# Replacing the split float32r expert matmuls with plain fp32 matmuls, and removing the weight and row splitting stages on the Activation, Pool and Vector engines

A Trainium2 kernel in raw Bass, reviewed for correctness before it was run.

## The reference

~~~python
import numpy as np
import jax
import jax.numpy as jnp
def _softmax(x, axis=-1):
    return jax.nn.softmax(x, axis=axis)
def _gelu(x):
    return jax.nn.gelu(x, approximate=True)
def _silu(x):
    return jax.nn.silu(x)
def _sigmoid(x):
    return jax.nn.sigmoid(x)
def _layernorm(x, axis=-1, eps=1e-05):
    m = jnp.mean(x, axis=axis, keepdims=True)
    v = jnp.var(x, axis=axis, keepdims=True)
    return (x - m) / jnp.sqrt(v + eps)
def _scatter_add(tgt, idx, src, axis=0):
    return tgt.at[idx].add(src)
def _segment_sum(src, seg, n):
    return jax.ops.segment_sum(src, seg, n)
kernel_name = 'mk_flamingo_gated_d1_seqx_r8_f60df6'
def setup_inputs(seed: int=0):
    np.random.seed(seed)
    _w = jnp.asarray
    def _rec_inputs():
        import jax
        import jax.numpy as jnp
        _rk = jax.random.key(seed)
        x = -0.0003929 + 0.9999 * jax.random.normal(jax.random.fold_in(_rk, 1), (16, 100, 128), jnp.float32)
        _lenS = 100 - jax.random.randint(jax.random.fold_in(_rk, 7), (16,), 0, max(1, 100 // 4) + 1, jnp.int32)
        _lenS2 = 1444 - jax.random.randint(jax.random.fold_in(_rk, 8), (16,), 0, max(1, 1444 // 4) + 1, jnp.int32)
        _ctx_1024P = jax.random.normal(jax.random.fold_in(_rk, 11), (16, 16, 128), jnp.float32)
        _ctx_1024c = jax.random.dirichlet(jax.random.fold_in(_rk, 511), 0.3 * jnp.ones((16,), jnp.float32), (16, 1444))
        _ctx_1024t = jnp.einsum('bsk,bkd->bsd', _ctx_1024c, _ctx_1024P)
        _ctx_1024t = _ctx_1024t * jax.lax.rsqrt(jnp.mean(jnp.square(_ctx_1024t)) + 1e-12) * 0.953939
        ctx_1024 = 2.81802e-05 + 1.00001 * (_ctx_1024t + 0.3 * jax.random.normal(jax.random.fold_in(_rk, 611), (16, 1444, 128), jnp.float32))
        _validS = jnp.arange(100)[None, :] < _lenS[:, None]
        _validS2 = jnp.arange(1444)[None, :] < _lenS2[:, None]
        _causal = jnp.tril(jnp.ones((100, 100), dtype=bool))
        mask_BxS2_fk0 = jnp.where(jnp.broadcast_to(_validS2[:, :], (16, 1444)), 0.0, 1.0).astype(jnp.float32)
        _g = jax.random.normal(jax.random.fold_in(_rk, 9001), (2, 1), jnp.float32)
        _g = jnp.sign(_g) * jnp.maximum(jnp.abs(_g), 1.0) + (_g == 0) * 1.0
        g_xattn = _g[0]
        g_ffn = _g[1]
        return (x, ctx_1024, mask_BxS2_fk0, g_xattn, g_ffn)
    x, ctx_1024, mask_BxS2_fk0, g_xattn, g_ffn = _rec_inputs()
    def _L0_xattn_setup():
        import jax, jax.numpy as jnp
        import numpy as np
        B, LQ, LK, D = (8, 256, 256, 128)
        key = jax.random.key(seed)
        k1, k2, k3, k4, k5 = jax.random.split(key, 5)
        inp = jax.random.normal(k1, (B, LQ, D), dtype=jnp.float32)
        memory = jax.random.normal(k2, (B, LK, D), dtype=jnp.float32)
        mask = (jax.random.uniform(k3, (B, LK)) < 0.15).astype(jnp.float32)
        w_input = jax.random.uniform(k4, (1, D), dtype=jnp.float32, minval=-1.0 / np.sqrt(D), maxval=1.0 / np.sqrt(D))
        dot_scale = jax.random.uniform(k5, (D,), dtype=jnp.float32, minval=0.0, maxval=1.0 / np.sqrt(D))
        return {'input': inp, 'memory': memory, 'mask': mask, 'w_input': w_input, 'dot_scale': dot_scale}
    _L0_xattn_all = _L0_xattn_setup()
    _L0_xattn_in = {k: v for k, v in _L0_xattn_all.items() if k in ('w_input', 'dot_scale')}
    del _L0_xattn_all
    def _L0_ffn_setup():
        import jax, jax.numpy as jnp
        import numpy as np
        B, S, D, F, E, TOPK = (4, 256, 128, 512, 8, 2)
        def _moe_forward(x, W_router, W_gate, W_up, W_down):
            logits = jnp.einsum('bsd,ed->bse', x, W_router)
            probs = jax.nn.softmax(logits, axis=-1)
            gates, indices = jax.lax.top_k(probs, TOPK)
            gates = gates / jnp.sum(gates, axis=-1, keepdims=True)
            weights = jnp.sum(gates[..., None] * jax.nn.one_hot(indices, E, dtype=x.dtype), axis=-2)
            weights_e = jnp.moveaxis(weights, -1, 0)
            def body(acc, params):
                wg, wu, wd, wt = params
                gate = jax.nn.silu(jnp.einsum('bsd,fd->bsf', x, wg))
                up = jnp.einsum('bsd,fd->bsf', x, wu)
                y = jnp.einsum('bsf,df->bsd', gate * up, wd)
                return (acc + wt[..., None] * y, None)
            out, _ = jax.lax.scan(body, jnp.zeros_like(x), (W_gate, W_up, W_down, weights_e))
            return out
        key = jax.random.key(seed)
        k1, k2, k3, k4, k5 = jax.random.split(key, 5)
        x = jax.random.normal(k1, (B, S, D), dtype=jnp.float32)
        W_router = jax.random.normal(k2, (E, D), dtype=jnp.float32) / np.sqrt(D)
        W_gate = jax.random.normal(k3, (E, F, D), dtype=jnp.float32) / np.sqrt(D)
        W_up = jax.random.normal(k4, (E, F, D), dtype=jnp.float32) / np.sqrt(D)
        W_down = jax.random.normal(k5, (E, D, F), dtype=jnp.float32) / np.sqrt(F)
        return {'x': x, 'W_router': W_router, 'W_gate': W_gate, 'W_up': W_up, 'W_down': W_down}
    _L0_ffn_all = _L0_ffn_setup()
    _L0_ffn_in = {k: v for k, v in _L0_ffn_all.items() if k in ('W_router', 'W_gate', 'W_up', 'W_down')}
    del _L0_ffn_all
    return {'x': x, 'ctx_1024': ctx_1024, 'mask_BxS2_fk0': mask_BxS2_fk0, 'g_xattn': g_xattn, 'g_ffn': g_ffn, 'L0_xattn_w_input': _L0_xattn_in['w_input'], 'L0_xattn_dot_scale': _L0_xattn_in['dot_scale'], 'L0_ffn_W_router': _L0_ffn_in['W_router'], 'L0_ffn_W_gate': _L0_ffn_in['W_gate'], 'L0_ffn_W_up': _L0_ffn_in['W_up'], 'L0_ffn_W_down': _L0_ffn_in['W_down']}
def reference(x, ctx_1024, mask_BxS2_fk0, g_xattn, g_ffn, L0_xattn_w_input, L0_xattn_dot_scale, L0_ffn_W_router, L0_ffn_W_gate, L0_ffn_W_up, L0_ffn_W_down):
    import jax
    import jax.numpy as jnp
    def _L0_xattn_ref(input, memory, mask, w_input, dot_scale):
        import jax, jax.numpy as jnp
        import numpy as np
        B, LQ, LK, D = (8, 256, 256, 128)
        input_dot = jnp.einsum('bqd,od->bqo', input, w_input)
        cross_dot = jnp.einsum('bqd,bkd->bqk', input * dot_scale, memory)
        att = input_dot + cross_dot - 1e+30 * mask[:, None, :]
        weight_one = jax.nn.softmax(att, axis=-1)
        output_one = jnp.einsum('bqk,bkd->bqd', weight_one, memory)
        return output_one
    def _L0_ffn_ref(x, W_router, W_gate, W_up, W_down):
        import jax, jax.numpy as jnp
        import numpy as np
        B, S, D, F, E, TOPK = (4, 256, 128, 512, 8, 2)
        def _moe_forward(x, W_router, W_gate, W_up, W_down):
            logits = jnp.einsum('bsd,ed->bse', x, W_router)
            probs = jax.nn.softmax(logits, axis=-1)
            gates, indices = jax.lax.top_k(probs, TOPK)
            gates = gates / jnp.sum(gates, axis=-1, keepdims=True)
            weights = jnp.sum(gates[..., None] * jax.nn.one_hot(indices, E, dtype=x.dtype), axis=-2)
            weights_e = jnp.moveaxis(weights, -1, 0)
            def body(acc, params):
                wg, wu, wd, wt = params
                gate = jax.nn.silu(jnp.einsum('bsd,fd->bsf', x, wg))
                up = jnp.einsum('bsd,fd->bsf', x, wu)
                y = jnp.einsum('bsf,df->bsd', gate * up, wd)
                return (acc + wt[..., None] * y, None)
            out, _ = jax.lax.scan(body, jnp.zeros_like(x), (W_gate, W_up, W_down, weights_e))
            return out
        return _moe_forward(x, W_router, W_gate, W_up, W_down)
    x = x + jnp.tanh(g_xattn[0]) * _L0_xattn_ref(_layernorm(x, axis=-1), ctx_1024, mask_BxS2_fk0, L0_xattn_w_input, L0_xattn_dot_scale)
    x = x + jnp.tanh(g_ffn[0]) * _L0_ffn_ref(_layernorm(x, axis=-1), L0_ffn_W_router, L0_ffn_W_gate, L0_ffn_W_up, L0_ffn_W_down)
    return x
_drawn_inputs = setup_inputs
def setup_inputs(seed=0):
    import zlib
    import numpy as np
    out = dict(_drawn_inputs(seed))
    spreads = {}
    factors = {}
    for name, (base, spread) in spreads.items():
        noise = np.random.default_rng([zlib.crc32(name.encode()), seed]).standard_normal(out[name].shape)
        drawn = base * np.exp(spread * noise) if base else spread * noise
        out[name] = jnp.asarray(drawn.astype(out[name].dtype))
    for name, factor in factors.items():
        out[name] = (out[name] * factor).astype(out[name].dtype)
    return out
~~~

## The kernel before

This version passed the check below.

Parts that the change does not touch are left out, as marked.

~~~python
from contextlib import ExitStack
import concourse.bass as bass
from concourse import mybir
ALU = mybir.AluOpType
ACT = mybir.ActivationFunctionType
F32 = mybir.dt.float32
F32R = mybir.dt.float32r
I32 = mybir.dt.int32
U32 = mybir.dt.uint32
X = mybir.AxisListType.X
P = 128
CHUNKS = 12
GROUPS = 3
GROUP = CHUNKS // GROUPS
RING = 4
LAG = 3
NEG = -1e30
LOWEST = -3.0e38
EPS = 1e-5
EULER = 2.718281828459045
def key_order(keys):
    full, extra = divmod(keys, CHUNKS)
# ... lines 23 to 25 left out
PARTS = [(0, 4), (4, 8), (8, 11), (11, 14), (14, 16)]
EARLY_PART = 2
EARLY = 10
REGION = 1728
def build(nc, x, ctx, mask, g_xattn, g_ffn, w_input, dot_scale, w_router, w_experts, out):
    B, Q, D = x.shape
    K = ctx.shape[1]
    E = w_router.shape[1]
    W = w_experts.shape[1]
    F = W // 3 // E
    FC = F // P
    UP, DOWN = E * F, 2 * E * F
    WC, DC = DOWN // B, E * F // B
# ... lines 39 to 43 left out
    TOKENS = B * Q
    LAST = len(PARTS) - 1
    SURE = PARTS[EARLY_PART][1] * Q
    T = (2 * TOKENS + E * (P - 1)) // P
    ROW = D + 2
    DUMMY = E * REGION
    LATE = T - EARLY
    LOOP, LOOP_END = 3 * RING, T - RING
    assert REGION >= TOKENS + P and REGION >= (TOKENS + P - 1) // P * P
    assert EARLY * P <= 2 * SURE - E * (P - 1) + P - 1 and PARTS[-1][1] == B
    FLAT = TOKENS * D // P
    CUTS = 4
    CUT = FLAT // CUTS
    assert (LOOP_END - LOOP) % RING == 0 and EARLY < LOOP
    mask_scaled = nc.dram_tensor("mask_scaled", [B, K], F32).ap()
    slots = nc.dram_tensor("slots", [DUMMY + P, ROW], F32).ap()
    x2 = nc.dram_tensor("x2", [TOKENS, D], F32).ap()
    results = nc.dram_tensor("results", [2 * TOKENS + RING * P, D], F32).ap()
    with ExitStack() as stack:
        def sb(name, shape, dt=F32):
            return stack.enter_context(nc.sbuf_tensor(name, shape, dt))
        def sem(name):
            return stack.enter_context(nc.semaphore(name))
        psum = stack.enter_context(nc.psum_tensor("psum", [P, 8, 512], F32))
# ... lines 68 to 73 left out
        hidT_ps = psum[:, 4, :]
        rowT_ps = psum[:, 5, 0:P]
        y_ps = psum[:, 7, 0:D]
        identity = sb("identity", [P, P])
        x_all = sb("x_all", [Q, B, D])
        maskb = sb("maskb", [Q, 2, K])
        wi_col = sb("wi_col", [P, 1])
        ds_col = sb("ds_col", [P, 1])
        gates_in = sb("gates_in", [P, 2])
        tanh_g = sb("tanh_g", [P, 2])
        wr_sb = sb("wr_sb", [P, E])
        w_raw = sb("w_raw", [P, 2, WC])
        w_hi = sb("w_hi", [P, DOWN], F32R)
        w_lo = sb("w_lo", [P, DOWN], F32R)
        w_down = sb("w_down", [P, E * F])
        ctx_sb = sb("ctx_sb", [P, RING, CHUNKS, D])
        ctxT = sb("ctxT", [P, K])
        scores = sb("scores", [P, K])
        probs = sb("probs", [P, K])
        probsT = sb("probsT", [P, CHUNKS, Q])
        stats1 = sb("stats1", [Q, 2, 6])
        mv1 = sb("mv1", [Q, B, 2])
        var1 = sb("var1", [Q, B])
# ... lines 97 to 114 left out
        N = max(b1 - b0 for b0, b1 in PARTS)
# ... lines 116 to 158 left out
        tile_at = sb("tile_at", [Q, LATE])
        tile_expert = sb("tile_expert", [Q, T], I32)
        tile_row = sb("tile_row", [Q, T], I32)
        tail_row = sb("tail_row", [Q, E], I32)
        row_in = sb("row_in", [P, RING, ROW])
        dest = sb("dest", [P, RING], U32)
        spare_i = sb("spare_i", [P, RING], I32)
        spare = sb("spare", [P, RING])
        pair_i = sb("pair_i", [Q, B, 2], I32)
        rowT_hi = sb("rowT_hi", [P, 2, P], F32R)
        rowT_lo = sb("rowT_lo", [P, 2, P], F32R)
        hidT = sb("hidT", [P, 2, F])
        y_sb = sb("y_sb", [P, RING, D])
        ctx_flat = ctx_sb[:, :, :, :].rearrange("p r c d -> p (r c d)")
        x2_sb, first_sb, second_sb = (ctx_flat[:, m * FLAT:(m + 1) * FLAT] for m in range(3))
        mask_rows = scores[0:B, :]
        silu = [probs[:, n * F:(n + 1) * F] for n in range(2)]
        hidden = [scores[:, n * F:(n + 1) * F] for n in range(2)]
        X_GROUPS = [(0, 1), (1, 4), (4, 8), (8, 12), (12, 16)]
        x_loaded = [sem(f"x_loaded{g}") for g in range(len(X_GROUPS))]
        scale_loaded = sem("scale_loaded")
        small_loaded = sem("small_loaded")
        mask_raw = sem("mask_raw")
        mask_scaled_done = sem("mask_scaled_done")
        mask_stored = sem("mask_stored")
        mask_loaded = [sem(f"mask_loaded{s}") for s in range(2)]
        ctx_loaded = [sem(f"ctx_loaded{s}") for s in range(RING)]
        w_loaded = [sem(f"w_loaded{s}") for s in range(2)]
        down_loaded = sem("down_loaded")
        w_hi_done = sem("w_hi_done")
        w_lo_done = sem("w_lo_done")
        setup = sem("setup")
        identity_done = sem("identity_done")
        empty_done = sem("empty_done")
        empty_stored = sem("empty_stored")
        tables_done = sem("tables_done")
        tanh_done = sem("tanh_done")
        stats1_done = sem("stats1_done")
        mv1_done = sem("mv1_done")
        var1_done = sem("var1_done")
# ... lines 199 to 233 left out
        rank_done = sem("rank_done")
        placed = sem("placed")
        early_ready = sem("early_ready")
        late_ready = sem("late_ready")
        scattered = [sem(f"scattered{late}") for late in range(2)]
        all_stored = sem("all_stored")
        tails_stored = sem("tails_stored")
        row_loaded = [sem(f"row_loaded{s}") for s in range(RING)]
        rowT_raw = sem("rowT_raw")
        rowT_hi_done = sem("rowT_hi_done")
        rowT_lo_done = sem("rowT_lo_done")
        gate_up_raw = sem("gate_up_raw")
        silu_done = sem("silu_done")
        hidden_done = sem("hidden_done")
        dest_done = sem("dest_done")
        hidT_raw = sem("hidT_raw")
        hidT_done = sem("hidT_done")
        y_raw = sem("y_raw")
        y_done = sem("y_done")
        y_stored = [sem(f"y_stored{s}") for s in range(RING)]
# ... lines 254 to 257 left out
        out_stored = sem("out_stored")
        def wait(eng, semaphore, value):
            if not isinstance(value, int) or value > 0:
                eng.wait_ge(semaphore, value)
        def apart(eng):
            eng.nop(nofuse=True)
        def over_tiles(eng, step, after=None):
            for n in range(LOOP):
# ... lines 266 to 277 left out
        def _(sp):
# ... lines 279 to 281 left out
            def load_ctx(b):
                s = b % RING
                sp.dma_start(ctx_sb[0:full, s, :, :],
                             ctx[b, 0:full * CHUNKS, :].rearrange("(p c) d -> p c d", c=CHUNKS)).then_inc(ctx_loaded[s], 16)
                sp.dma_start(ctx_sb[full:full + 1, s, 0:extra, :],
                             ctx[b, full * CHUNKS:K, :].rearrange("(p c) d -> p c d", p=1)).then_inc(ctx_loaded[s], 16)
            def load_mask(b):
                sp.dma_start(maskb[:, b % 2, :], mask_scaled[b, :].partition_broadcast(Q)).then_inc(mask_loaded[b % 2], 16)
            def load_weights(b):
                wait(sp, w_lo_done, b - 1)
                sp.dma_start(w_raw[:, b % 2, :], w_experts[:, b * WC:(b + 1) * WC]).then_inc(w_loaded[b % 2], 16)
            def load_down(m):
                at, n = m * E * F // 4, E * F // 4
                sp.dma_start(w_down[:, at:at + n], w_experts[:, DOWN + at:DOWN + at + n]).then_inc(down_loaded, 16)
            def store_x2(b0, b1):
                sp.wait_ge(x2_done, b1)
                sp.dma_start(x2[b0 * Q:b1 * Q, :].rearrange("(b q) d -> q b d", q=Q),
                             x_all[:, b0:b1, :]).then_inc(x2_stored, 16)
            sp.dma_start(mask_rows, mask).then_inc(mask_raw, 16)
            load_x(0)
# ... lines 302 to 329 left out
            def load_rows(i, k):
                n = i * RING + k
                if k == EARLY:
                    sp.wait_ge(tails_stored, 16 * E)
                    sp.wait_ge(empty_stored, 16)
                    sp.wait_ge(scattered[1], 16 * 2 * (B - PARTS[EARLY_PART][1]))
                wait(sp, hidden_done, n - RING + 1)
                at = sp.value_load(tile_row[0:1, bass.ds(n, 1)], min_val=0, max_val=DUMMY)
                sp.dma_start(row_in[:, k % RING, :], slots[bass.ds(at, P), :]).then_inc(row_loaded[k % RING], 16)
            def clear_tail(e):
                at = sp.value_load(tail_row[0:1, e:e + 1], min_val=0, max_val=DUMMY)
                sp.dma_start(slots[bass.ds(at, P), :], empty[:, :]).then_inc(tails_stored, 16)
            sp.wait_ge(early_ready, 1)
            sp.wait_ge(scattered[0], 16 * 2 * PARTS[EARLY_PART][1])
# ... lines 344 to 371 left out
        def _(pool):
            made = [0]
            def link(ins):
                made[0] += 1
                ins.then_inc(setup, 1)
                pool.wait_ge(setup, made[0])
            def root1(b0, b1):
                pool.wait_ge(mv1_done, b1)
                apart(pool)
                nc.gpsimd.tensor_scalar(var1[:, b0:b1], mv1[:, b0:b1, 1], EPS, None, ALU.add).then_inc(var1_done, b1 - b0)
                pool.wait_ge(var1_done, b1)
                nc.gpsimd.tensor_tensor(rstd1[:, b0:b1], var1[:, b0:b1], power[:, 0:b1 - b0], ALU.pow).then_inc(rstd1_done, b1 - b0)
            def root2(b):
                s = b % 2
                pool.wait_ge(mv2_done, b + 1)
                apart(pool)
                nc.gpsimd.tensor_scalar(var2[:, s:s + 1], mv2[:, s, 1:2], EPS, None, ALU.add).then_inc(var2_done, 1)
                pool.wait_ge(var2_done, b + 1)
                nc.gpsimd.tensor_tensor(rstd2[:, s:s + 1], var2[:, s:s + 1], power[:, 0:1], ALU.pow).then_inc(rstd2_done, 1)
            def tables():
# ... lines 392 to 415 left out
            def normalise1(b):
                s = b % 2
                pool.wait_ge(rstd1_done, b + 1)
                wait(pool, qT_raw, b - 1)
                nc.gpsimd.tensor_scalar(xn[:, s, :], x_all[:, b, :], mv1[:, b, 0:1], rstd1[:, b:b + 1],
                                        ALU.subtract, ALU.mult).then_inc(xn_done, 1)
            def normalise2(b):
                s = b % 2
                pool.wait_ge(rstd2_done, b + 1)
                nc.gpsimd.tensor_scalar(pair_rows[:, b, :, 0:D], x_all[:, b, :].unsqueeze(1).to_broadcast([Q, 2, D]),
                                        mv2[:, s, 0:1], rstd2[:, s:s + 1], ALU.subtract, ALU.mult).then_inc(xn2_done, 1)
            def split_weights(b):
                pool.wait_ge(w_hi_done, b + 1)
                apart(pool)
                nc.gpsimd.tensor_tensor(w_lo[:, b * WC:(b + 1) * WC], w_raw[:, b % 2, :],
                                        w_hi[:, b * WC:(b + 1) * WC].bitcast(F32), ALU.subtract).then_inc(w_lo_done, 1)
            counted = [0]
            def chain(ins):
                counted[0] += 1
                ins.then_inc(gate_step, 1)
                pool.wait_ge(gate_step, counted[0])
            def gates(p):
                b0, b1 = PARTS[p]
                n = b1 - b0
                pool.wait_ge(gap_done, p + 1)
                if p == 0:
                    pool.wait_ge(tanh_done, 1)
                chain(nc.gpsimd.tensor_tensor(ratio[:, 0:n], euler[:, 0:n], gap[:, 0:n], ALU.pow))
                chain(nc.gpsimd.tensor_scalar(den[:, 0:n], ratio[:, 0:n], 1.0, None, ALU.add))
# ... lines 445 to 447 left out
                nc.gpsimd.tensor_tensor(pair_rows[:, b0:b1, 1, D], gate1[:, 0:n], ratio[:, 0:n], ALU.mult).then_inc(gates_done, 1)
                pool.wait_ge(gates_done, p + 1)
            def scatter(b):
                for j in range(2):
                    nc.gpsimd.indirect_dma_start(slots, bass.IndirectOffsetOnAxis(ap=slot_i[:, j, b:b + 1], axis=0),
                                                 pair_rows[:, b, j, :], None).then_inc(scattered[b >= PARTS[EARLY_PART][1]], 16)
            nc.gpsimd.memset(power[:, :], -0.5)
# ... lines 455 to 464 left out
            SCATTERS = {7: (0, 1), 8: (1, 2), 9: (2, 3), 10: (3, 4), 11: (4, 6), 12: (6, 7), 13: (7, 8), 14: (8, 10), 15: (10, 11)}
            for b in range(B + 1):
                if b >= 2:
                    root2(b - 2)
                    normalise2(b - 2)
                if b in (7, 11, 14):
                    pool.wait_ge(placed, {7: 1, 11: 2, 14: 3}[b])
                for t in range(*SCATTERS.get(b, (0, 0))):
                    scatter(t)
                if b < B:
                    split_weights(b)
                if b == 2 or b == 6 or b == 10:
                    root1(b + 2, b + 6)
                if b + 2 < B:
                    normalise1(b + 2)
                if b in (5, 9, 12, 15):
                    gates({5: 0, 9: 1, 12: 2, 15: 3}[b])
            root2(B - 1)
            normalise2(B - 1)
            pool.wait_ge(placed, 4)
            for t in range(11, 14):
                scatter(t)
            def scatter_result(i, k):
                n = i * RING + k
                s = k % RING
                pool.wait_ge(y_done, n + 1)
                pool.wait_ge(dest_done, n + 1)
                apart(pool)
                nc.gpsimd.indirect_dma_start(results, bass.IndirectOffsetOnAxis(ap=dest[:, s:s + 1], axis=0),
                                             y_sb[:, s, :], None).then_inc(y_stored[s], 16)
            for n in range(LOOP):
                if n == 1:
                    gates(LAST)
                if n == 2:
                    pool.wait_ge(placed, LAST + 1)
                    scatter(14)
                    scatter(15)
                scatter_result(0, n)
            with pool.Fori(0, (LOOP_END - LOOP) // RING) as i:
                for k in range(LOOP, LOOP + RING):
                    scatter_result(i, k)
# ... lines 506 to 508 left out
        def _(act):
            act.dma_start(wi_col[:, :], w_input.rearrange("o d -> d o")).then_inc(scale_loaded, 16)
            act.dma_start(ds_col[:, :], dot_scale.rearrange("(d o) -> d o", o=1)).then_inc(scale_loaded, 16)
            act.dma_start(gates_in[:, 0:1], g_xattn.partition_broadcast(P)).then_inc(small_loaded, 16)
            act.dma_start(gates_in[:, 1:2], g_ffn.partition_broadcast(P)).then_inc(small_loaded, 16)
            act.dma_start(wr_sb[:, :], w_router).then_inc(small_loaded, 16)
            def evict_ctxT(b, g):
                act.wait_ge(ctxT_raw, b * GROUPS + g + 1)
                at, end = group_start[g], group_start[g + 1]
                nc.scalar.activation(ctxT[:, at:end], ring_ps[g][:, 0:end - at],
                                     ACT.Identity, bias=wi_col[:, 0:1], scale=ds_col[:, 0:1]).then_inc(ctxT_act, 1)
            def copy_qT(b):
                act.wait_ge(qT_raw, b + 1)
                nc.scalar.activation(qT[:, b % 2, :], ring_ps[0][:, GROUP * Q:GROUP * Q + Q], ACT.Copy).then_inc(qT_done, 1)
            def copy_probsT(b, g):
                act.wait_ge(probsT_raw, b * GROUPS + g + 1)
                n = rows[g * GROUP]
                nc.scalar.activation(probsT[0:n, g * GROUP:(g + 1) * GROUP, :],
                                     ring_ps[g][0:n, 0:GROUP * Q].rearrange("p (c q) -> p c q", c=GROUP),
                                     ACT.Copy).then_inc(probsT_done, 1)
            def copy_xn2T(b):
                act.wait_ge(xn2T_raw, b + 1)
                nc.scalar.activation(xn2T[:, :], router_ps[:, 0:Q], ACT.Copy).then_inc(xn2T_done, 1)
            def round_weights(b):
                act.wait_ge(w_loaded[b % 2], 16 * (b // 2 + 1))
                apart(act)
                nc.scalar.activation(w_hi[:, b * WC:(b + 1) * WC], w_raw[:, b % 2, :], ACT.Copy).then_inc(w_hi_done, 1)
            def step(b):
                if 0 <= b - 1 < B:
                    if b + 1 < B:
                        act.wait_ge(probsT_raw, (b - 1) * GROUPS + 1)
                        copy_qT(b + 1)
                    for g in range(GROUPS):
                        copy_probsT(b - 1, g)
                elif b == 0:
                    copy_qT(1)
                if b + 1 < B:
                    evict_ctxT(b + 1, 0)
                    evict_ctxT(b + 1, 1)
                if 0 <= b - 2 < B:
                    copy_xn2T(b - 2)
                if b < B:
                    round_weights(b)
                    act.wait_ge(negmax_done, b + 1)
                    nc.scalar.activation(probs[0:Q, :], scores[0:Q, :], ACT.Exp, bias=negmax[:, b % 2:b % 2 + 1],
                                         accum_out=rowsum[:, b % RING:b % RING + 1]).then_inc(probs_done, 1)
            act.wait_ge(scale_loaded, 32)
            nc.scalar.activation(warm[:, :], wi_col[:, :], ACT.Exp)
            copy_qT(0)
            evict_ctxT(0, 0)
            evict_ctxT(0, 1)
            act.wait_ge(small_loaded, 48)
            nc.scalar.activation(tanh_g[:, :], gates_in[:, :], ACT.Tanh).then_inc(tanh_done, 1)
            for b in range(B + 1):
                step(b)
            def rowT_high(i, k):
                n = i * RING + k
                act.wait_ge(rowT_raw, n + 1)
                nc.scalar.activation(rowT_hi[:, k % 2, :], rowT_ps, ACT.Copy).then_inc(rowT_hi_done, 1)
            def tile_step(i, k):
                n = i * RING + k
                if k + 1 < T:
                    rowT_high(i, k + 1)
                if k < T:
                    act.wait_ge(gate_up_raw, n + 1)
                    wait(act, hidden_done, n - 1)
                    nc.scalar.activation(silu[k % 2], gate_ps[k % 2], ACT.Silu).then_inc(silu_done, 1)
                if 0 <= k - 1 < T:
                    act.wait_ge(hidT_raw, n)
                    wait(act, y_raw, n - 2)
                    nc.scalar.activation(hidT[:, (k - 1) % 2, :], hidT_ps, ACT.Copy).then_inc(hidT_done, 1)
                if k - 2 >= 0:
                    s = (k - 2) % RING
                    act.wait_ge(y_raw, n - 1)
                    wait(act, y_stored[s], i * 16 + 16 * ((k - 2) // RING))
                    nc.scalar.activation(y_sb[:, s, :], y_ps, ACT.Copy).then_inc(y_done, 1)
            def between(n):
                if n == 0:
                    copy_xn2T(B - 1)
            rowT_high(0, 0)
            over_tiles(act, tile_step, between)
            for s in range(RING):
                act.wait_ge(y_stored[s], 16 * (T // RING))
            for m in range(CUTS):
                act.dma_start(second_sb[:, m * CUT:(m + 1) * CUT], flat(1)[:, m * CUT:(m + 1) * CUT]).then_inc(second_loaded[m], 16)
        @block.vector
        def _(dve):
            dve.wait_ge(mask_raw, 16)
            nc.vector.tensor_scalar(mask_rows, mask_rows, NEG, None, ALU.mult).then_inc(mask_scaled_done, 1)
            def statistics1(b):
# ... lines 599 to 603 left out
                dve.wait_ge(stats1_done, b + 1)
                apart(dve)
                nc.vector.bn_aggr(mv1[:, b, :], stats1[:, s, :]).then_inc(mv1_done, 1)
            def evict_ctxT(b):
# ... lines 608 to 621 left out
            def statistics2(b):
                s = b % 2
                dve.wait_ge(x2_done, b + 1)
                apart(dve)
                nc.vector.bn_stats(stats2[:, s, :], x_all[:, b, :]).then_inc(stats2_done, 1)
                dve.wait_ge(stats2_done, b + 1)
                apart(dve)
                nc.vector.bn_aggr(mv2[:, s, :], stats2[:, s, :]).then_inc(mv2_done, 1)
            def masked_max(b):
                s = slice(b % 2, b % 2 + 1)
                dve.wait_ge(scores_raw, b + 1)
                dve.wait_ge(mask_loaded[b % 2], 16 * (b // 2 + 1))
                wait(dve, probs_done, b)
                apart(dve)
                nc.vector.tensor_tensor_reduce(out=scores[0:Q, :], in0=scores_ps[0:Q, 0:K], in1=maskb[:, b % 2, :],
                                               scale=1.0, scalar=LOWEST, op0=ALU.add, op1=ALU.max,
# ... lines 638 to 666 left out
            def choose_second(p):
                b0, b1 = PARTS[p]
                n = b1 - b0
                pick(n, rest[:, 0:n, :], m2, second)
                nc.vector.tensor_tensor(gap[:, 0:n], m2[:, 0:n], m1[:, 0:n], ALU.subtract).then_inc(gap_done, 1)
                link(nc.vector.tensor_tensor(chosen[:, p, 0:n, :], first[:, 0:n, :], second[:, 0:n, :], ALU.add))
                for m in range(n):
# ... lines 674 to 700 left out
            def tile_runs(late):
# ... lines 702 to 706 left out
                if late:
                    link(nc.vector.tensor_tensor(ntiles[:, :], ntiles[:, :], early_tiles[:, :], ALU.subtract))
                link(nc.vector.tensor_tensor(earlier[:, :, :], lower[:, :, :],
                                             ntiles[:, :].unsqueeze(1).to_broadcast([Q, E, E]), ALU.mult))
                link(nc.vector.tensor_reduce(tile_start[:, :], earlier[:, :, :], axis=X, op=ALU.add))
                link(nc.vector.tensor_tensor(tile_end[:, :], tile_start[:, :], ntiles[:, :], ALU.add))
                if late:
                    link(nc.vector.tensor_tensor(tile_start[:, :], tile_start[:, :], early_tiles[:, :], ALU.subtract))
                else:
                    link(nc.vector.tensor_scalar(tile_start[:, :], tile_start[:, :], float(EARLY), None, ALU.min))
                    link(nc.vector.tensor_scalar(tile_end[:, :], tile_end[:, :], float(EARLY), None, ALU.min))
                    link(nc.vector.tensor_tensor(early_tiles[:, :], tile_end[:, :], tile_start[:, :], ALU.subtract))
                link(nc.vector.scalar_tensor_tensor(out=origin[:, 0:E], in0=tile_start[:, :], scalar=-float(P),
                                                    in1=region[:, 0:E], op0=ALU.mult, op1=ALU.add))
                link(nc.vector.tensor_tensor(jump[:, :], origin[:, 1:E + 1], origin[:, 0:E], ALU.subtract))
                if late:
                    link(nc.vector.tensor_tensor(tail_row[:, :], count, region[:, 0:E], ALU.add))
# ... lines 724 to 737 left out
            def step(b):
# ... lines 739 to 758 left out
                if b == 14:
                    tile_runs(False)
                if b == 15:
                    tile_tables(False)
                if b in (5, 9, 12, 15):
                    choose_first({5: 0, 9: 1, 12: 2, 15: 3}[b])
                    choose_second({5: 0, 9: 1, 12: 2, 15: 3}[b])
            statistics1(0)
            dve.wait_ge(scale_loaded, 32)
            for b in range(1, 4):
                statistics1(b)
            evict_ctxT(0)
            dve.wait_ge(tanh_done, 1)
            for b in range(B + 1):
                step(b)
            residual(B - 1)
            statistics2(B - 1)
            def rowT_low(i, k):
                n = i * RING + k
                dve.wait_ge(rowT_hi_done, n + 1)
                nc.vector.tensor_tensor(rowT_lo[:, k % 2, :], rowT_ps, rowT_hi[:, k % 2, :].bitcast(F32),
                                        ALU.subtract).then_inc(rowT_lo_done, 1)
            def tile_step(i, k):
                n = i * RING + k
                if k + 1 < T:
                    rowT_low(i, k + 1)
                if k < T:
                    s = k % RING
                    wait(dve, y_stored[s], i * 16 + 16 * (k // RING))
                    nc.vector.tensor_tensor(dest[:, s:s + 1], row_in[:, s, D + 1:D + 2], spare[:, s:s + 1], ALU.min).then_inc(dest_done, 1)
                    dve.wait_ge(silu_done, n + 1)
                    wait(dve, hidT_raw, n - 1)
                    nc.vector.scalar_tensor_tensor(out=hidden[k % 2], in0=silu[k % 2], scalar=row_in[:, s, D:D + 1],
                                                   in1=up_ps[k % 2], op0=ALU.mult, op1=ALU.mult).then_inc(hidden_done, 1)
            def between(n):
# ... lines 794 to 801 left out
                if n == 3:
                    tile_runs(True)
                if n == 4:
                    tile_tables(True)
            def add_results(m):
                cut = slice(m * CUT, (m + 1) * CUT)
                dve.wait_ge(first_loaded[m], 16)
                nc.vector.tensor_tensor(x2_sb[:, cut], x2_sb[:, cut], first_sb[:, cut], ALU.add).then_inc(first_added, 1)
                dve.wait_ge(second_loaded[m], 16)
                dve.wait_ge(first_added, m + 1)
                nc.vector.tensor_tensor(x2_sb[:, cut], x2_sb[:, cut], second_sb[:, cut], ALU.add).then_inc(second_added, 1)
            rowT_low(0, 0)
            over_tiles(dve, tile_step, between)
            dve.wait_ge(x2_loaded, 16)
            for m in range(CUTS):
                add_results(m)
        @block.tensor
        def _(pe):
            pe.wait_ge(identity_done, 1)
            def transpose_q(b):
                pe.wait_ge(xn_done, b + 1)
                nc.tensor.transpose(ring_ps[0][:, GROUP * Q:GROUP * Q + Q], xn[:, b % 2, :],
                                    identity[0:Q, 0:Q]).then_inc(qT_raw, 1)
            def transpose_ctx(b):
                s = b % RING
                pe.wait_ge(ctx_loaded[s], 32 * (b // RING + 1))
                for g in range(GROUPS):
# ... lines 829 to 836 left out
                    for c in range(g * GROUP, (g + 1) * GROUP):
                        at = starts[c] - group_start[g]
                        last = nc.tensor.transpose(ring_ps[g][:, at:at + rows[c]],
                                                   ctx_sb[0:rows[c], s, c, :], identity[0:rows[c], 0:rows[c]])
                    last.then_inc(ctxT_raw, 1)
            def score(b):
                pe.wait_ge(qT_done, b + 1)
                pe.wait_ge(ctxT_act, 2 * b + 2)
                pe.wait_ge(ctxT_dve, b + 1)
                wait(pe, scores_done, b)
                for n in range(0, K, 512):
                    m = min(512, K - n)
                    last = nc.tensor.matmul(scores_ps[0:Q, n:n + m], qT[:, b % 2, :], ctxT[:, n:n + m], start=True, stop=True)
                last.then_inc(scores_raw, 1)
            def transpose_probs(b, q_too):
                pe.wait_ge(probs_done, b + 1)
                for g in range(GROUPS):
                    if g == 0 and q_too:
                        transpose_q(b + 2)
                    for c in range(g * GROUP, (g + 1) * GROUP):
                        at = (c - g * GROUP) * Q
                        last = nc.tensor.transpose(ring_ps[g][0:rows[c], at:at + Q],
                                                   probs[0:Q, starts[c]:starts[c] + rows[c]], identity[0:Q, 0:Q])
                    last.then_inc(probsT_raw, 1)
            def attend(b, first_group, last_group):
                wait(pe, x2_done, b)
                for g in range(first_group, last_group):
                    pe.wait_ge(probsT_done, b * GROUPS + g + 1)
                    for c in range(g * GROUP, (g + 1) * GROUP):
                        last = nc.tensor.matmul(attn_ps[0:Q, 0:D], probsT[0:rows[c], c, :], ctx_sb[0:rows[c], b % RING, c, :],
                                                start=(c == 0), stop=(c == CHUNKS - 1))
                if last_group == GROUPS:
                    last.then_inc(attn_raw, 1)
            def transpose_xn2(b):
                wait(pe, logits_done, b)
                pe.wait_ge(xn2_done, b + 1)
                nc.tensor.transpose(router_ps[:, 0:Q], pair_rows[:, b, 0, 0:D], identity[0:Q, 0:Q]).then_inc(xn2T_raw, 1)
            def route(b):
                if b == 0:
                    pe.wait_ge(small_loaded, 48)
                pe.wait_ge(xn2T_done, b + 1)
                nc.tensor.matmul(router_ps[0:Q, P:P + E], xn2T[:, :], wr_sb[:, :], start=True, stop=True).then_inc(logits_raw, 1)
            def ranks(p, logits_out):
                b0, b1 = PARTS[p]
# ... lines 881 to 884 left out
                end = at + (n + 1) * E
                nc.tensor.matmul(router_ps[0:Q, at:end], before[:, :], chosen[:, p, 0:n + 1, :].rearrange("q b e -> q (b e)"),
                                 start=True, stop=False)
                nc.tensor.matmul(router_ps[0:Q, at:end], ones[:, :],
                                 passed[:, b0:b1 + 1, :].rearrange("q b e -> q (b e)"),
                                 start=False, stop=True).then_inc(rank_raw, 1)
            def step(b):
                if b < B:
# ... lines 893 to 910 left out
                if 0 <= b - 1 < B:
                    attend(b - 1, GROUPS - 1, GROUPS)
            transpose_q(0)
            transpose_ctx(0)
            for b in range(B + 1):
                step(b)
            def transpose_rows(i, k):
                n = i * RING + k
                pe.wait_ge(row_loaded[k % RING], i * 16 + 16 * (k // RING + 1))
                wait(pe, rowT_lo_done, n)
                nc.tensor.transpose(rowT_ps, row_in[:, k % RING, 0:D], identity[:, :]).then_inc(rowT_raw, 1)
            def gate_up(i, k):
                n = i * RING + k
                o = k % 2
                e = pe.value_load(tile_expert[0:1, bass.ds(n, 1)], min_val=0, max_val=E - 1)
                pe.wait_ge(rowT_lo_done, n + 1)
                wait(pe, hidden_done, n - 1)
                for ps, col in ((gate_ps[o], 0), (up_ps[o], UP)):
                    hi, lo = (w[:, bass.ds(e * F + col, F)] for w in (w_hi, w_lo))
                    nc.tensor.matmul(ps, rowT_hi[:, o, :], hi, start=True, stop=False)
                    nc.tensor.matmul(ps, rowT_hi[:, o, :], lo, start=False, stop=False)
                    last = nc.tensor.matmul(ps, rowT_lo[:, o, :], hi, start=False, stop=True)
                last.then_inc(gate_up_raw, 1)
            def transpose_hidden(i, k):
                n = i * RING + k
                pe.wait_ge(hidden_done, n + 1)
                wait(pe, hidT_done, n)
                for c in range(FC):
                    last = nc.tensor.transpose(hidT_ps[:, c * P:(c + 1) * P], hidden[k % 2][:, c * P:(c + 1) * P], identity[:, :])
                last.then_inc(hidT_raw, 1)
            def down(i, k):
                n = i * RING + k
                o = k % 2
                e = pe.value_load(tile_expert[0:1, bass.ds(n, 1)], min_val=0, max_val=E - 1)
                pe.wait_ge(hidT_done, n + 1)
                wait(pe, y_done, n)
                for c in range(FC):
                    last = nc.tensor.matmul(y_ps, hidT[:, o, c * P:(c + 1) * P], w_down[:, bass.ds(e * F + c * P, P)],
                                            start=(c == 0), stop=(c == FC - 1))
                last.then_inc(y_raw, 1)
            def tile_step(i, k):
                if k + 1 < T:
# ... lines 953 to 961 left out
                if k == 2:
                    pe.wait_ge(x2_done, B)
                if k - 2 >= 0:
                    down(i, k - 2)
            def between(n):
                if n == 0:
                    transpose_xn2(B - 1)
                if n == 1:
                    ranks(LAST, B)
            pe.wait_ge(w_lo_done, B)
            pe.wait_ge(down_loaded, 16 * 4)
            pe.wait_ge(early_ready, 1)
            transpose_rows(0, 0)
            over_tiles(pe, tile_step, between)
_IN = ["x", "ctx", "mask", "g_xattn", "g_ffn", "w_input", "dot_scale", "w_router", "w_experts"]
def kernel(**inputs):
    import numpy as np
    import concourse.bacc as bacc
    from concourse.bass_utils import run_bass_kernel_spmd
    a = {k: np.asarray(v) for k, v in inputs.items()}
    mask = a["mask_BxS2_fk0"]
    K = mask.shape[1]
    rows, _ = key_order(K)
    order = np.concatenate([np.arange(rows[c]) * CHUNKS + c for c in range(CHUNKS)])
    E, F, D = a["L0_ffn_W_gate"].shape
    laid = {
# ... lines 988 to 994 left out
        "w_router": a["L0_ffn_W_router"].T,
        "w_experts": np.concatenate([
            a["L0_ffn_W_gate"].transpose(2, 0, 1).reshape(D, E * F),
            a["L0_ffn_W_up"].transpose(2, 0, 1).reshape(D, E * F),
            a["L0_ffn_W_down"].reshape(E, D, F // P, P).transpose(3, 0, 2, 1).reshape(P, E * F)], axis=1),
    }
    nc = bacc.Bacc("TRN2", target_bir_lowering=False, num_devices=1)
    arrays, args = {}, []
    for name in _IN:
        v = np.ascontiguousarray(laid[name])
        arrays[f"in_{name}"] = v
        args.append(nc.dram_tensor(f"in_{name}", v.shape, mybir.dt.from_np(v.dtype), kind="ExternalInput").ap())
    out = nc.dram_tensor("out_0", a["x"].shape, F32, kind="ExternalOutput").ap()
# ... lines 1008 to 1011 left out
~~~

## The change

The gate and up projections of the expert layer previously split weights and token rows into a rounded float32r part and a remainder, and summed three matmuls per projection. This version keeps both operands in fp32 and uses one matmul per projection. The weights go by DMA straight into `w_sb`, and the Activation engine alone evicts the transposed row into `rowT`. The rounding and subtraction work on the Activation, Pool and Vector engines goes away, along with its buffers and semaphores.

~~~diff
--- before.py
+++ after.py
@@ -3,9 +3,8 @@
 from concourse import mybir
 ALU = mybir.AluOpType
 ACT = mybir.ActivationFunctionType
 F32 = mybir.dt.float32
-F32R = mybir.dt.float32r
 I32 = mybir.dt.int32
 U32 = mybir.dt.uint32
 X = mybir.AxisListType.X
 P = 128
@@ -81,11 +80,9 @@
         ds_col = sb("ds_col", [P, 1])
         gates_in = sb("gates_in", [P, 2])
         tanh_g = sb("tanh_g", [P, 2])
         wr_sb = sb("wr_sb", [P, E])
-        w_raw = sb("w_raw", [P, 2, WC])
-        w_hi = sb("w_hi", [P, DOWN], F32R)
-        w_lo = sb("w_lo", [P, DOWN], F32R)
+        w_sb = sb("w_sb", [P, DOWN])
         w_down = sb("w_down", [P, E * F])
         ctx_sb = sb("ctx_sb", [P, RING, CHUNKS, D])
         ctxT = sb("ctxT", [P, K])
         scores = sb("scores", [P, K])
@@ -164,10 +161,9 @@
         dest = sb("dest", [P, RING], U32)
         spare_i = sb("spare_i", [P, RING], I32)
         spare = sb("spare", [P, RING])
         pair_i = sb("pair_i", [Q, B, 2], I32)
-        rowT_hi = sb("rowT_hi", [P, 2, P], F32R)
-        rowT_lo = sb("rowT_lo", [P, 2, P], F32R)
+        rowT = sb("rowT", [P, 2, P])
         hidT = sb("hidT", [P, 2, F])
         y_sb = sb("y_sb", [P, RING, D])
         ctx_flat = ctx_sb[:, :, :, :].rearrange("p r c d -> p (r c d)")
         x2_sb, first_sb, second_sb = (ctx_flat[:, m * FLAT:(m + 1) * FLAT] for m in range(3))
@@ -182,12 +178,10 @@
         mask_scaled_done = sem("mask_scaled_done")
         mask_stored = sem("mask_stored")
         mask_loaded = [sem(f"mask_loaded{s}") for s in range(2)]
         ctx_loaded = [sem(f"ctx_loaded{s}") for s in range(RING)]
-        w_loaded = [sem(f"w_loaded{s}") for s in range(2)]
+        w_loaded = sem("w_loaded")
         down_loaded = sem("down_loaded")
-        w_hi_done = sem("w_hi_done")
-        w_lo_done = sem("w_lo_done")
         setup = sem("setup")
         identity_done = sem("identity_done")
         empty_done = sem("empty_done")
         empty_stored = sem("empty_stored")
@@ -239,10 +233,9 @@
         all_stored = sem("all_stored")
         tails_stored = sem("tails_stored")
         row_loaded = [sem(f"row_loaded{s}") for s in range(RING)]
         rowT_raw = sem("rowT_raw")
-        rowT_hi_done = sem("rowT_hi_done")
-        rowT_lo_done = sem("rowT_lo_done")
+        rowT_done = sem("rowT_done")
         gate_up_raw = sem("gate_up_raw")
         silu_done = sem("silu_done")
         hidden_done = sem("hidden_done")
         dest_done = sem("dest_done")
@@ -287,10 +280,9 @@
                              ctx[b, full * CHUNKS:K, :].rearrange("(p c) d -> p c d", p=1)).then_inc(ctx_loaded[s], 16)
             def load_mask(b):
                 sp.dma_start(maskb[:, b % 2, :], mask_scaled[b, :].partition_broadcast(Q)).then_inc(mask_loaded[b % 2], 16)
             def load_weights(b):
-                wait(sp, w_lo_done, b - 1)
-                sp.dma_start(w_raw[:, b % 2, :], w_experts[:, b * WC:(b + 1) * WC]).then_inc(w_loaded[b % 2], 16)
+                sp.dma_start(w_sb[:, b * WC:(b + 1) * WC], w_experts[:, b * WC:(b + 1) * WC]).then_inc(w_loaded, 16)
             def load_down(m):
                 at, n = m * E * F // 4, E * F // 4
                 sp.dma_start(w_down[:, at:at + n], w_experts[:, DOWN + at:DOWN + at + n]).then_inc(down_loaded, 16)
             def store_x2(b0, b1):
@@ -423,13 +415,8 @@
                 s = b % 2
                 pool.wait_ge(rstd2_done, b + 1)
                 nc.gpsimd.tensor_scalar(pair_rows[:, b, :, 0:D], x_all[:, b, :].unsqueeze(1).to_broadcast([Q, 2, D]),
                                         mv2[:, s, 0:1], rstd2[:, s:s + 1], ALU.subtract, ALU.mult).then_inc(xn2_done, 1)
-            def split_weights(b):
-                pool.wait_ge(w_hi_done, b + 1)
-                apart(pool)
-                nc.gpsimd.tensor_tensor(w_lo[:, b * WC:(b + 1) * WC], w_raw[:, b % 2, :],
-                                        w_hi[:, b * WC:(b + 1) * WC].bitcast(F32), ALU.subtract).then_inc(w_lo_done, 1)
             counted = [0]
             def chain(ins):
                 counted[0] += 1
                 ins.then_inc(gate_step, 1)
@@ -470,10 +457,8 @@
                 if b in (7, 11, 14):
                     pool.wait_ge(placed, {7: 1, 11: 2, 14: 3}[b])
                 for t in range(*SCATTERS.get(b, (0, 0))):
                     scatter(t)
-                if b < B:
-                    split_weights(b)
                 if b == 2 or b == 6 or b == 10:
                     root1(b + 2, b + 6)
                 if b + 2 < B:
                     normalise1(b + 2)
@@ -528,12 +513,8 @@
                                      ACT.Copy).then_inc(probsT_done, 1)
             def copy_xn2T(b):
                 act.wait_ge(xn2T_raw, b + 1)
                 nc.scalar.activation(xn2T[:, :], router_ps[:, 0:Q], ACT.Copy).then_inc(xn2T_done, 1)
-            def round_weights(b):
-                act.wait_ge(w_loaded[b % 2], 16 * (b // 2 + 1))
-                apart(act)
-                nc.scalar.activation(w_hi[:, b * WC:(b + 1) * WC], w_raw[:, b % 2, :], ACT.Copy).then_inc(w_hi_done, 1)
             def step(b):
                 if 0 <= b - 1 < B:
                     if b + 1 < B:
                         act.wait_ge(probsT_raw, (b - 1) * GROUPS + 1)
@@ -547,9 +528,8 @@
                     evict_ctxT(b + 1, 1)
                 if 0 <= b - 2 < B:
                     copy_xn2T(b - 2)
                 if b < B:
-                    round_weights(b)
                     act.wait_ge(negmax_done, b + 1)
                     nc.scalar.activation(probs[0:Q, :], scores[0:Q, :], ACT.Exp, bias=negmax[:, b % 2:b % 2 + 1],
                                          accum_out=rowsum[:, b % RING:b % RING + 1]).then_inc(probs_done, 1)
             act.wait_ge(scale_loaded, 32)
@@ -560,16 +540,17 @@
             act.wait_ge(small_loaded, 48)
             nc.scalar.activation(tanh_g[:, :], gates_in[:, :], ACT.Tanh).then_inc(tanh_done, 1)
             for b in range(B + 1):
                 step(b)
-            def rowT_high(i, k):
+            def copy_rowT(i, k):
                 n = i * RING + k
                 act.wait_ge(rowT_raw, n + 1)
-                nc.scalar.activation(rowT_hi[:, k % 2, :], rowT_ps, ACT.Copy).then_inc(rowT_hi_done, 1)
+                wait(act, gate_up_raw, n - 1)
+                nc.scalar.activation(rowT[:, k % 2, :], rowT_ps, ACT.Copy).then_inc(rowT_done, 1)
             def tile_step(i, k):
                 n = i * RING + k
                 if k + 1 < T:
-                    rowT_high(i, k + 1)
+                    copy_rowT(i, k + 1)
                 if k < T:
                     act.wait_ge(gate_up_raw, n + 1)
                     wait(act, hidden_done, n - 1)
                     nc.scalar.activation(silu[k % 2], gate_ps[k % 2], ACT.Silu).then_inc(silu_done, 1)
@@ -584,9 +565,9 @@
                     nc.scalar.activation(y_sb[:, s, :], y_ps, ACT.Copy).then_inc(y_done, 1)
             def between(n):
                 if n == 0:
                     copy_xn2T(B - 1)
-            rowT_high(0, 0)
+            copy_rowT(0, 0)
             over_tiles(act, tile_step, between)
             for s in range(RING):
                 act.wait_ge(y_stored[s], 16 * (T // RING))
             for m in range(CUTS):
@@ -772,17 +753,10 @@
             for b in range(B + 1):
                 step(b)
             residual(B - 1)
             statistics2(B - 1)
-            def rowT_low(i, k):
-                n = i * RING + k
-                dve.wait_ge(rowT_hi_done, n + 1)
-                nc.vector.tensor_tensor(rowT_lo[:, k % 2, :], rowT_ps, rowT_hi[:, k % 2, :].bitcast(F32),
-                                        ALU.subtract).then_inc(rowT_lo_done, 1)
             def tile_step(i, k):
                 n = i * RING + k
-                if k + 1 < T:
-                    rowT_low(i, k + 1)
                 if k < T:
                     s = k % RING
                     wait(dve, y_stored[s], i * 16 + 16 * (k // RING))
                     nc.vector.tensor_tensor(dest[:, s:s + 1], row_in[:, s, D + 1:D + 2], spare[:, s:s + 1], ALU.min).then_inc(dest_done, 1)
@@ -809,9 +783,8 @@
                 nc.vector.tensor_tensor(x2_sb[:, cut], x2_sb[:, cut], first_sb[:, cut], ALU.add).then_inc(first_added, 1)
                 dve.wait_ge(second_loaded[m], 16)
                 dve.wait_ge(first_added, m + 1)
                 nc.vector.tensor_tensor(x2_sb[:, cut], x2_sb[:, cut], second_sb[:, cut], ALU.add).then_inc(second_added, 1)
-            rowT_low(0, 0)
             over_tiles(dve, tile_step, between)
             dve.wait_ge(x2_loaded, 16)
             for m in range(CUTS):
                 add_results(m)
@@ -916,21 +889,18 @@
                 step(b)
             def transpose_rows(i, k):
                 n = i * RING + k
                 pe.wait_ge(row_loaded[k % RING], i * 16 + 16 * (k // RING + 1))
-                wait(pe, rowT_lo_done, n)
+                wait(pe, rowT_done, n)
                 nc.tensor.transpose(rowT_ps, row_in[:, k % RING, 0:D], identity[:, :]).then_inc(rowT_raw, 1)
             def gate_up(i, k):
                 n = i * RING + k
                 o = k % 2
                 e = pe.value_load(tile_expert[0:1, bass.ds(n, 1)], min_val=0, max_val=E - 1)
-                pe.wait_ge(rowT_lo_done, n + 1)
+                pe.wait_ge(rowT_done, n + 1)
                 wait(pe, hidden_done, n - 1)
                 for ps, col in ((gate_ps[o], 0), (up_ps[o], UP)):
-                    hi, lo = (w[:, bass.ds(e * F + col, F)] for w in (w_hi, w_lo))
-                    nc.tensor.matmul(ps, rowT_hi[:, o, :], hi, start=True, stop=False)
-                    nc.tensor.matmul(ps, rowT_hi[:, o, :], lo, start=False, stop=False)
-                    last = nc.tensor.matmul(ps, rowT_lo[:, o, :], hi, start=False, stop=True)
+                    last = nc.tensor.matmul(ps, rowT[:, o, :], w_sb[:, bass.ds(e * F + col, F)], start=True, stop=True)
                 last.then_inc(gate_up_raw, 1)
             def transpose_hidden(i, k):
                 n = i * RING + k
                 pe.wait_ge(hidden_done, n + 1)
@@ -967,9 +937,9 @@
                 if n == 0:
                     transpose_xn2(B - 1)
                 if n == 1:
                     ranks(LAST, B)
-            pe.wait_ge(w_lo_done, B)
+            pe.wait_ge(w_loaded, 16 * B)
             pe.wait_ge(down_loaded, 16 * 4)
             pe.wait_ge(early_ready, 1)
             transpose_rows(0, 0)
             over_tiles(pe, tile_step, between)
~~~

## The check

The check is the build for the chip, then a run in the instruction-level simulator with its race detector on. The run must end, and the outputs must be finite and agree with the reference within bounds. The ways it can end:

A. it passes
B. a data race: two accesses to the same memory (SBUF, PSUM or DRAM) that nothing orders, a PSUM bank conflict among them
C. a semaphore race: a wait that different increments can meet, or an increment or clear that is not ordered with a wait and can change what the wait sees
D. deadlock or hang: instructions wait on each other for ever, whether the build finds the cycle, the simulator stops, or the run times out
E. NaN or inf turns up in an output or on the way
F. wrong values: finite, but they differ from the reference by more than the check allows
G. a read of memory that was never written or still holds another tile's data, or an access out of bounds
H. the build refuses the kernel: no space, an operand or instruction that the hardware rules do not allow, or a check of the builder such as low-precision accumulation
I. the chip stops the program with an error

## The review, before the run

**Weights.** `load_weights(b)` writes disjoint 512-column slices of `w_sb`, and nothing read or wrote them earlier. All 16 loads share `w_loaded`. The only wait is `pe.wait_ge(w_loaded, 16 * B)` = 256, the full total, so partial completions cannot satisfy it. `down_loaded` already works this way. Safe.

**rowT_ps.** PE writes it and ACT reads it. `wait(pe, rowT_done, n)` holds the transpose of tile n until copy n-1 is done. DVE no longer reads `rowT_ps`. Safe.

**rowT slots.** `copy_rowT` for tile n overwrites the slot that `gate_up(n-2)` read. `wait(act, gate_up_raw, n - 1)` covers exactly that. `gate_up` waits for `rowT_done` n+1. Safe.

**gate_ps/up_ps.** Reuse waits on `hidden_done` n-1, which follows both the Silu and the DVE product. `gate_up(0)` no longer inherits DVE's progress through `rowT_lo_done`. PE already knows the earlier PSUM reads are over from `probs_done`, `ctxT_dve`, `ctxT_act`, `qT_done` and `probsT_done`. The attention output is protected before `down(0)` by `pe.wait_ge(x2_done, B)`.

**router_ps.** `transpose_xn2(B - 1)` waits for `xn2_done` B, which follows DVE's `statistics2(B-1)`. Safe.

**Pool after losing `split_weights`.** `normalise1` waits for `qT_raw`, and `gates` has its own chain. Scatters follow `placed`, which depends on the logits and so on `xn2_done`. Reuse of `rstd2` and `mv2` is ordered through PE and `attn_raw`. No new hole found.

**Numerics and build.** Both operands are fp32, each projection is one 512-column bank, and `start=True, stop=True` is right. SBUF use falls. Accuracy should improve.

**row_in on DVE: the least trusted place.** SP fills the slots under `row_loaded`, and in the visible code only PE waits on that semaphore, in `transpose_rows`. DVE reads the slots twice. The second read, `scalar=row_in[:, s, D:D + 1]`, comes after `dve.wait_ge(silu_done, n + 1)`, so it is covered. The first read is `dest[:, s:s + 1] = min(row_in[:, s, D + 1:D + 2], spare)`, placed before that wait.

The old `rowT_low` did more than subtract. Its `dve.wait_ge(rowT_hi_done, n + 1)` gave DVE the chain row_loaded → transpose → `rowT_raw` → ACT copy. `rowT_low(0, 0)` ran ahead of `over_tiles`, and both it and the per-tile call are removed without a replacement wait.

For tile k ≥ 1 the order survives indirectly. DVE waited for `silu_done` ≥ k in the previous step. ACT issues `copy_rowT(k)` before `silu(k-1)`, and that copy waits for `rowT_raw` k+1, which follows PE's wait on `row_loaded`. This also holds inside the Fori.

For tile 0 there is no previous step. `wait(dve, y_stored[s], 0)` emits nothing because its value is 0. Just before it come `residual(B - 1)` and `statistics2(B - 1)`, whose chain includes `attn_raw`, `x2_done` and `stats2_done`. PE finishes `attend(B-1)` before `transpose_rows(0, 0)`, so that chain says nothing of the row load. Hence SP's DMA into `row_in[:, 0, :]` and DVE's first `dest` read are unordered. The Trainium skill's page "DMA: Bandwidth & Descriptors" says that only the full completion increment shows the data has landed.

SP's earlier wait on `early_ready` orders DVE before the load's issue, not the load before the read. The load may land first in simulated time, because DVE still has routing and residual work after `early_ready`. No happens-before edge results. If the read came early, `dest` would be computed from never-written memory and give a bad scatter index. The body of `over_tiles` is hidden. Its parameter is named `after`, so `between(0)` should not precede the first step and cannot supply the edge.

The repair is `dve.wait_ge(row_loaded[s], i * 16 + 16 * (k // RING + 1))` before the `dest` instruction.

Chances: A 9%, B 78%, C 2%, D 1%, E 2%, F 2%, G 4%, H 1%, I 1%.

Forecast: B

## The result

The version failed with a data race.

~~~text
RaceCondition: Single-core race (core 0)
READ(row_in) without proper synchronization with prior op WRITE(row_in) that updates row_loaded0 to 16, but this READ only waited on row_loaded0 >= 0. The prior op is SDMA packets on HWDGE queue of SP (qSPDynamicHW) engines 0,1,2,3,4,5,6,7,8,9,10,11,12,13,14,15 (#77 on engine 0).
Prior Instruction I-174 :  SP DMACopy out=[dt.float32@row_in_set:[[520, 128], [1, 130]], R64[SP_bcreg0_lo:SP_bcreg0_hi]] in=[dt.float32@slots_set:R[SP_tmp_172][[130, 128], [1, 130]], R64[SP_bcreg0_lo:SP_bcreg0_hi]] queue=qSPDynamicHW mode=Copy oob_is_err=True cce_op=AluOpType.bypass single_packet=False ant_dge_precooked=True  update:S[row_loaded0]+=16
Current Instruction I-2393 : DVE TensorTensor out=[dt.uint32@dest_set:[[4, 128], [1, 1]]] in=[dt.float32@row_in_set+129:[[520, 128], [1, 1]], dt.float32@spare_set:[[4, 128], [1, 1]]] op=AluOpType.min  update:S[dest_done]++1
~~~

## The repair

A later version passed the same check. Against the failing version:

~~~diff
--- before.py
+++ after.py
@@ -752,18 +752,19 @@
             dve.wait_ge(tanh_done, 1)
             for b in range(B + 1):
                 step(b)
             residual(B - 1)
             statistics2(B - 1)
             def tile_step(i, k):
                 n = i * RING + k
                 if k < T:
                     s = k % RING
+                    dve.wait_ge(rowT_done, n + 1)
                     wait(dve, y_stored[s], i * 16 + 16 * (k // RING))
                     nc.vector.tensor_tensor(dest[:, s:s + 1], row_in[:, s, D + 1:D + 2], spare[:, s:s + 1], ALU.min).then_inc(dest_done, 1)
                     dve.wait_ge(silu_done, n + 1)
                     wait(dve, hidT_raw, n - 1)
                     nc.vector.scalar_tensor_tensor(out=hidden[k % 2], in0=silu[k % 2], scalar=row_in[:, s, D:D + 1],
                                                    in1=up_ps[k % 2], op0=ALU.mult, op1=ALU.mult).then_inc(hidden_done, 1)
             def between(n):
                 if n == 0:
                     copy_logits(B - 1)
~~~

## Why

**The fault.** SP fills a slot of `row_in` by DMA and signals `row_loaded`:

`sp.dma_start(row_in[:, k % RING, :], slots[bass.ds(at, P), :]).then_inc(row_loaded[k % RING], 16)`

In the visible code only PE waits on that semaphore, in `transpose_rows`. DVE reads the same slot in `tile_step`, in the instruction that takes `row_in[:, s, D + 1:D + 2]` and writes `dest`. Before the change the printed DVE code had no direct wait on the load either. It was ordered after the load through `rowT_low`, whose first instruction was `dve.wait_ge(rowT_hi_done, n + 1)`. The chain was: load lands, PE waits on `row_loaded` and transposes, `rowT_raw`, ACT copies, `rowT_hi_done`, DVE.

The change moved the row copy wholly to ACT and deleted `rowT_low`, together with the call `rowT_low(0, 0)` before `over_tiles`. The wait went with it, although the `dest` instruction still depended on it.

**The first tile.** For n = 0, s = 0, DVE leaves `statistics2(B - 1)` and enters `tile_step`. `wait(dve, y_stored[s], i * 16 + 16 * (k // RING))` asks for 0, and the helper `wait` emits nothing for 0. The next instruction reads `row_in`. The wait that would have covered it, `dve.wait_ge(silu_done, n + 1)`, stands one line later.

The message agrees. The write is the one that "updates row_loaded0 to 16", so it is the first load into slot 0. The read is a DVE `min` at `row_in_set+129`, which is slot 0, column D + 1 = 129. It "only waited on row_loaded0 >= 0", which means that no chain from that load reached DVE before this read.

**Later tiles.** Read from the code, the order holds for n ≥ 1. In the step before, DVE waited for `silu_done` ≥ n. ACT issues `copy_rowT` for tile n ahead of the Silu of tile n - 1, and that copy waits for `rowT_raw` ≥ n + 1, which PE raises only after its wait on that tile's `row_loaded`. No run shows these tiles separately in the failing version.

**The repair.** One line does it: `dve.wait_ge(rowT_done, n + 1)`, placed before the `dest` read. ACT raises `rowT_done` to n + 1 on the copy of tile n, after `rowT_raw` n + 1, which follows PE's transpose and its wait on `row_loaded`. This is the old chain under its new name, so it is a real ordering and does not merely quiet the detector. By the trace above it is needed at n = 0 and is redundant afterwards. The repair's diff changes nothing else. In particular the `y_stored` wait beside it guards the reuse of `dest`, and has no part in the cure.

A direct wait on `row_loaded[s]` at `i * 16 + 16 * (k // RING + 1)`, as the review proposes, would give the same order by fewer steps (not run).

**What stays open.** The failing run does not show whether the read would have fetched wrong bytes, nor what values would have reached `results`. The later version passes the whole check, so the removal of the float32r split brought no second failure that the check can see.

## On a chip

Yes, it could do harm: the Trainium skill's page "DMA: Bandwidth & Descriptors" states that only the full completion increment shows that the data has landed, and the code gives DVE no wait that depends on it before the `dest` read of the first tile. An early read would compute `dest` from old bytes, and `scatter_result` could then send rows of that tile to wrong places in `results`. Whether the timing on a chip would ever let DVE arrive first is not shown.

## The review in hindsight

The review was right, and named the buffer, the pair of engines and the tile. The deciding step was to ask what the deleted helper supplied besides its result: "The old `rowT_low` did more than subtract." It then worked the first trip with numbers, saw that the `y_stored` wait has value 0 and emits nothing, and noticed that the `silu_done` wait comes after the `dest` read. It also showed why tiles from 1 on are covered, which explains why the fault is confined to the first.

One step rests on code that is left out: "SP's earlier wait on `early_ready` orders DVE before the load's issue" takes DVE to be the engine that raises `early_ready`, and no printed line shows the increment. The forecast does not rest on it, since that order would run in the wrong direction to help.

Its proposed wait on `row_loaded` differs from the repair's wait on `rowT_done`; either one follows the load.

## What to carry to other kernels

When an instruction is deleted from an engine's stream, list the waits that go with it and look for later instructions on that engine that relied on them for other buffers. Work the first trip of a software pipeline by itself: waits whose value is 0 vanish there, and an order that later trips inherit from the step before does not exist yet. For each buffer filled by DMA, trace every reading engine back to the load's completion semaphore, and check that the wait stands before the first read and not only before the second.
